# A change to a kernel

A Trainium2 kernel in raw Bass. Each change is traced through the code before it is run; then its result is given, and at the end why.

## The inputs

From the reference program:

~~~python
kernel_name = 'mk_adaln_attn_ffn_d2_seqx_r4_5018b5'
~~~

The reference program's inputs, by name, type and shape:

~~~text
x: float32 [8, 256, 256]
cond_1024: float32 [8, 256]
L0_cond_Wx: float32 [256, 1024]
L0_cond_Wh: float32 [256, 1024]
L0_cond_b: float32 [1024]
L0_attn_Wq: float32 [256, 256]
L0_attn_Wk: float32 [256, 256]
L0_attn_Wv: float32 [256, 256]
L0_attn_Wo: float32 [256, 256]
L0_cond2_Wx: float32 [256, 256]
L0_cond2_Wh: float32 [256, 256]
L0_cond2_b: float32 [256]
L0_ffn_Wm: float32 [256, 256]
L0_ffn_bm: float32 [256]
L0_ffn_expert_emb: float32 [32, 16]
L0_ffn_W1: float32 [16, 32, 128]
L0_ffn_b1: float32 [16, 128]
L0_ffn_W2: float32 [16, 128, 32]
L0_ffn_b2: float32 [16, 32]
L0_ffn_Wo: float32 [256, 256]
L0_ffn_bo: float32 [256]
L1_cond_Wx: float32 [256, 1024]
L1_cond_Wh: float32 [256, 1024]
L1_cond_b: float32 [1024]
L1_attn_Wq: float32 [256, 256]
L1_attn_bq: float32 [256]
L1_attn_Wk: float32 [256, 256]
L1_attn_bk: float32 [256]
L1_attn_Wv: float32 [256, 2048]
L1_attn_bv: float32 [2048]
L1_attn_gamma: float32 [256]
L1_attn_beta: float32 [256]
L1_cond2_W_z: float32 [256, 256]
L1_cond2_U_z: float32 [256, 256]
L1_cond2_C_z: float32 [256, 256]
L1_cond2_b_z: float32 [256]
L1_cond2_W_r: float32 [256, 256]
L1_cond2_U_r: float32 [256, 256]
L1_cond2_C_r: float32 [256, 256]
L1_cond2_b_r: float32 [256]
L1_cond2_W: float32 [256, 256]
L1_cond2_U: float32 [256, 256]
L1_cond2_C: float32 [256, 256]
L1_cond2_b: float32 [256]
L1_ffn_Wg: float32 [8, 256]
L1_ffn_routing_bias: float32 [8]
L1_ffn_W1: float32 [8, 682, 256]
L1_ffn_W2: float32 [8, 682, 256]
L1_ffn_W3: float32 [8, 256, 682]
L1_ffn_Ws1: float32 [682, 256]
L1_ffn_Ws2: float32 [682, 256]
L1_ffn_Ws3: float32 [256, 682]
~~~

## The kernel

This version passes the check below. Parts that the changes do not touch are left out, as marked.

~~~python
import math
from contextlib import ExitStack
from dataclasses import dataclass
import numpy as np
import concourse.bass as bass
from concourse import mybir
F32 = mybir.dt.float32
F16 = mybir.dt.float16
U32 = mybir.dt.uint32
ALU = mybir.AluOpType
ACT = mybir.ActivationFunctionType
AX_X = mybir.AxisListType.X
# ... lines 13 to 16 left out
KT = D // P
C = 16
CW = C * B
HALF = CW // 2
QS = 4
# ... lines 22 to 25 left out
S = 64.0
# ... lines 27 to 47 left out
    return (routes if slot in (6, 8, 9, 10, 11, 14, 15) else attends if slot in (0, 2, 3, 4, 5, 7) else
            emits if slot == 1 else lambda i: False)
Z_AT = {k: n for n, k in enumerate((i, slot) for i in range(NI) for slot in range(C) if z_uses(slot)(i))}
# ... lines 51 to 55 left out
def split_matmul(pe, out, w, x, start, last=False):
    ins = None
    for k in range(KT):
        for wp, xp in ((0, 0), (1, 0), (0, 1)):
            ins = pe.matmul(out, w[wp](k), x[xp](k), start=start, stop=last and k == KT - 1 and xp == 1,
                            skip_group_check=True)
            start = False
    return ins
def pipeline_one(nc, t, xs, hs1, x2d, late, qkv):
    with ExitStack() as ctx:
        def sb(name, shape, dt=F32):
            return ctx.enter_context(nc.sbuf_tensor(name, shape, dt))
        def sem(name):
            return ctx.enter_context(nc.semaphore(name))
# ... lines 70 to 193 left out
        def cols(hi, lo, a, b):
            return (lambda k: hi[:, k, a:b], lambda k: lo[:, k, a:b])
# ... lines 196 to 210 left out
        loaded_const, rest_in, e_in, rest_hi, rest_lo, rest_row, row2_sent = (
            sem("s_" + n) for n in ("const", "rest", "e", "hi", "lo", "row", "row2"))
# ... lines 213 to 244 left out
        with ExitStack() as st:
            def stage(name, shape):
                return st.enter_context(nc.sbuf_tensor("st_" + name, shape, F32))
# ... lines 248 to 284 left out
            def _(act):
# ... lines 286 to 290 left out
                for src, hi, _lo, f in jobs():
                    act.activation(hi, src, ACT.Copy, scale=f).then_inc(hi_done, 1)
# ... lines 293 to 298 left out
            def _(dve):
# ... lines 300 to 305 left out
                for n, (src, hi, lo, f) in enumerate(jobs()):
                    dve.wait_ge(hi_done, n + 1)
                    dve.scalar_tensor_tensor(out=lo, in0=src, scalar=f, in1=hi, op0=ALU.mult,
                                             op1=ALU.subtract).then_inc(lo_done, 1)
                for n, (a, b, f) in enumerate(bias_jobs()):
# ... lines 311 to 317 left out
                for j, hist in enumerate((c_hh, c_hl)):
# ... lines 319 to 327 left out
        l_hi, l_32, l_lo = (sem("l_" + n) for n in ("hi", "32", "lo"))
        c_pe, c_hi, c_32, c_lo = (sem("c_" + n) for n in ("pe", "hi", "32", "lo"))
# ... lines 330 to 341 left out
        pre_a, pre_q, pre_g, v_sum, prep_hi, prep_lo, prep_set, row_in, rows_out = (
            sem("p_" + n) for n in ("a", "q", "g", "v_sum", "hi", "lo", "set", "row_in", "rows_out"))
        n_mean, n_d, n_sq, n_var, n_va, n_sqrt, n_root, n_diag, n_spread, n_x, n_hi, n_lo = (
            sem("n_" + n) for n in ("mean", "d", "sq", "var", "va", "sqrt", "root", "diag", "spread", "x", "hi", "lo"))
# ... lines 346 to 348 left out
        def gate_block(ae, j, par):
            return lg_b[par][j * 32:(j + 1) * 32, :, ae, :]
        def columns(w, k, j):
            return w[:, k, j * 256:(j + 1) * 256]
        def project_quad(pe, name, ae, quad, par, xh, xl, fresh):
            r = slice(quad * QW, (quad + 1) * QW)
            o = NB[name + "_b"][0]
            for k in range(KT):
                for w, x in ((w_hi, xh), (w_lo, xh), (w_hi, xl)):
                    for j in range(4):
                        pe.matmul(gate_block(ae, j, par), x[:, k, r], columns(w[name + "_wx"], k, j),
                                  start=fresh and k == 0 and w is w_hi and x is xh, stop=False,
                                  skip_group_check=True, tile_position=(0, j * 32))
            for j in range(4):
                last = pe.matmul(gate_block(ae, j, par), ones2[:, 0:QW], brow[:, o + j * 256:o + (j + 1) * 256],
                                 start=False, stop=False, skip_group_check=True, tile_position=(0, j * 32))
            return last
        def project_c(pe):
            for m in range(KT):
                pe.matmul(g_c[:, :, m, :], bias("c_b", m), ones2[:, :], start=(m == 0), stop=False,
                          skip_group_check=True)
                last = split_matmul(pe, g_c[:, :, m, :], wh("c_wx", m), cols(x1_h, x1_l, 0, CW), False)
# ... lines 371 to 398 left out
        with ExitStack() as st:
# ... lines 400 to 408 left out
            def _(pe):
                for par in range(2):
                    for j in range(4):
                        pe.matmul(lg_b[par][:, j, :, :], x1_h[:, 0, :], x1_h[:, 0, :], start=(j == 0), stop=True,
                                  skip_group_check=True)
# ... lines 414 to 421 left out
        def _(sp):
# ... lines 423 to 428 left out
            for g, n in enumerate("zrh"):
# ... lines 430 to 437 left out
            for i in range(LAG, NI):
# ... lines 439 to 446 left out
                elif i == NCH + 1:
                    sp.wait_ge(v_sum, NSV + 1)
                    sp.dma_start(bv_dram.rearrange("(p k) -> p k", p=P), s_bv[:, :]).then_inc(row_in, 16)
                    for g, n in enumerate("zrh"):
# ... lines 451 to 462 left out
        def _(pe):
            def lstm_step(i, slot):
                n = i * C + slot
                par, u = slot // QS % 2, slot % QS
                on = [(0, "a_wh")] * (i < NCH) + [(1, "e_wh")] * (n >= FIRST_STEP["e"])
                pe.wait_ge(l_hi, n)
                for w, part in ((w_hi, 0), (w_lo, 0), (w_hi, 1)):
                    if part == 1:
                        pe.wait_ge(l_lo, n)
                    for ae, name in on:
                        for k in range(KT):
                            for j in range(4):
                                last = pe.matmul(gate_block(ae, j, par), lh[:, part, ae, k, u, :],
                                                 columns(w[name], k, j), start=False, stop=(part == 1 and k == KT - 1),
                                                 skip_group_check=True, tile_position=(0, j * 32))
                last.then_inc(l_pe, 1)
            def project_steps(i, slot):
                a_next = i < NCH and slot in (1, 5, 9, 13) and not (i == NCH - 1 and slot == 13)
                e_next = LAG <= i < NI and slot in (3, 6, 10, 14)
                par = (slot // QS + 1) % 2
                if a_next or e_next:
                    pe.wait_ge(l_turn, i * C + slot // QS * QS)
                if a_next:
                    if slot == 13:
                        pe.wait_ge(x_split, 3 * (i + 1))
                    project_quad(pe, "a", 0, (slot // QS + 1) % QS, par, x_h, x_l, True)
                if e_next:
# ... lines 490 to 492 left out
                    project_quad(pe, "e", 1, slot // QS, par, x2_h, x2_l, not a_before)
            def rnn_step(i, slot):
# ... lines 495 to 501 left out
                for m in range(KT):
                    for k in range(KT):
                        for wt in (w_hi, w_lo):
                            pe.matmul(g_c[:, s, m, :], wt["c_wh"][:, k, m * P:(m + 1) * P],
                                      c_hh[:, k, prev:prev + B], start=False, stop=False, skip_group_check=True)
                pe.wait_ge(c_lo, n)
                for m in range(KT):
                    for k in range(KT):
                        last = pe.matmul(g_c[:, s, m, :], w_hi["c_wh"][:, k, m * P:(m + 1) * P],
                                         c_hl[:, k, prev:prev + B], start=False, stop=(k == KT - 1),
                                         skip_group_check=True)
                last.then_inc(c_pe, 1)
            def misc(i, slot):
# ... lines 515 to 517 left out
                if slot == 0:
                    pe.wait_ge(ac_copied, 2 * i)
                    for j, n in enumerate(("wq", "wk")):
                        for m in range(KT):
                            o = (2 * j + m) * P
                            last = split_matmul(pe, z[:, o:o + P], wh(n, m), cols(ac_h, ac_l, 0, CW),
                                                start=(o == 0), last=True)
                elif slot == 1:
                    pe.wait_ge(om_split, i - LAG + 1)
                    for m in range(KT):
                        o = z[:, m * P:(m + 1) * P]
                        pe.matmul(o, bias("f_bo", m), ones2[:, :], start=(m == 0), stop=False,
                                  skip_group_check=True)
                        last = split_matmul(pe, o, wh("f_wo", m), cols(om_h, om_l, 0, CW), False, last=True)
                elif 2 <= slot <= 5:
                    r = 32 * (slot - 2)
                    for q in range(4):
                        last = pe.matmul(z[:, q * CW:(q + 1) * CW], k32[r:r + 32, q % 2, q // 2, :],
                                         q32[r:r + 32, q // 2, :], start=(q == 0), stop=True, skip_group_check=True,
                                         tile_position=(r, 0))
                elif slot == 7:
                    pe.wait_ge(at_split, 2 * i)
                    for m in range(KT):
                        last = split_matmul(pe, z[:, m * P:(m + 1) * P], wh("wo", m), cols(at_h, at_l, 0, CW),
                                            start=(m == 0), last=True)
                elif slot in (6, 9):
                    r = slice(0, HALF) if slot == 6 else slice(HALF, CW)
                    pe.wait_ge(c_lo, (i - 2) * C + (C // 2 if slot == 6 else C))
                    for m in range(KT):
                        o = z[:, m * HALF:(m + 1) * HALF]
                        pe.matmul(o, bias("f_bm", m), ones2[:, 0:HALF], start=(m == 0), stop=False,
                                  skip_group_check=True)
                        last = split_matmul(pe, o, wh("f_wm", m), (lambda k: c_hh[:, k, r], lambda k: c_hl[:, k, r]),
                                            False, last=True)
                elif slot in (8, 10):
                    for h in range(NH):
                        for part, tk in enumerate((tk_h, tk_l)):
                            last = pe.matmul(z[:, h * HALF:(h + 1) * HALF], copies[:, part, h % 4, :], tk[:, h // 4, :],
                                             start=(h == 0 and part == 0), stop=(part == 1), skip_group_check=True)
                elif slot == 11:
                    for h in range(NH):
                        last = pe.matmul(z[:, h * E1:(h + 1) * E1], tst[:, i % 2, h, :], es[:, :],
                                         start=(h == 0), stop=True, skip_group_check=True)
                elif slot == 14:
                    pe.wait_ge(route, ROUTE * (i - 1))
                    last = pe.matmul(z[:, 0:P], wts[:, :, :].rearrange("p h e -> p (h e)"), ident[:, :],
                                     is_transpose=True, start=True, stop=True, skip_group_check=True)
                elif slot == 15:
                    for m in range(KT):
                        for b2, wt in ((b2_hi, wt_h), (b2_lo, wt_h), (b2_hi, wt_l)):
                            last = pe.matmul(z[:, m * P:(m + 1) * P], b2[:, m * P:(m + 1) * P], wt[:, :],
                                             start=(m == 0 and b2 is b2_hi and wt is wt_h), stop=(wt is wt_l),
                                             skip_group_check=True)
# ... lines 571 to 581 left out
            def spread(i, slot):
# ... lines 583 to 591 left out
                for k in range(KT):
                    for wt in (wt_h, wt_l):
                        last = pe.matmul(gp[:, k, :], sel[:, n % E1, k, :], wt[:, :], start=(k == 0 and wt is wt_h),
                                         stop=(wt is wt_l), skip_group_check=True)
                last.then_inc(gp_full, 1)
            def values(i, slot):
                if i > 1:
                    pe.wait_ge(nd_read, 2 * (i - 1))
                split_matmul(pe, gp[:, KT:2 * KT, :].rearrange("p k n -> p (k n)"),
# ... lines 601 to 603 left out
            def sums(i, m):
# ... lines 605 to 608 left out
                for part in range(2):
                    for e in range(2):
                        for j in range(4):
                            w = v_pad[:, 4 * m + j, e, :] if part == 0 else ones_pad[:, e, :]
                            h = 2 * j + e
                            last = pe.matmul(gp[j * 32:(j + 1) * 32, KT + part, :], w, sw[:, h // 4, h % 4, :],
                                             start=(e == 0), stop=(e == 1), skip_group_check=True,
                                             tile_position=(0, j * 32))
                last.then_inc(nd_full, 1)
            def w2(i, slot):
# ... lines 619 to 624 left out
                for q in range(4):
                    last = pe.matmul(yo[q * HD:(q + 1) * HD, :, :], w2f[:, n % E1, :], tok[:, :, q, :], start=True,
                                     stop=True, skip_group_check=True, tile_position=(0, q * HD))
# ... lines 628 to 639 left out
            def norm_var(u):
# ... lines 641 to 644 left out
                for j in range(n):
                    for k in range(KT):
                        last = pe.matmul(xy[1][:, c + j:c + j + 1], sq[u % 2][:, k, j * CW:(j + 1) * CW],
                                         mean_w[:, 0:1], start=(c + j == 0 and k == 0), stop=(k == KT - 1),
                                         skip_group_check=True)
# ... lines 650 to 657 left out
            def condition(m):
# ... lines 659 to 662 left out
                pe.matmul(o, s_gb[0:1, m * P:(m + 1) * P], s_one[0:1, :], start=(m == 0), stop=False,
                          skip_group_check=True)
                for k in range(KT):
                    last = pe.matmul(o, s_c[:, k, m * P:(m + 1) * P], s_cz[:, k, :], start=False, stop=(k == KT - 1),
                                     skip_group_check=True)
# ... lines 668 to 705 left out
        def _(act):
# ... lines 707 to 784 left out
            def rest_high(i, slot):
# ... lines 786 to 792 left out
                src, hi, _lo, f = rest[n]
                act.activation(hi, src, ACT.Copy, scale=f).then_inc(rest_hi, 1)
# ... lines 795 to 797 left out
            def split_high(i, slot):
# ... lines 799 to 811 left out
                src, hi, _lo, f = split[n]
                act.activation(hi, src, ACT.Copy, scale=f).then_inc(prep_hi, 1)
# ... lines 814 to 879 left out
        def _(dve):
# ... lines 881 to 1038 left out
            def rest_low(i, slot):
# ... lines 1040 to 1043 left out
                src, hi, lo, f = rest[n]
                dve.wait_ge(rest_hi, n + 1 + min(n, nb))
                if lo is not None:
                    dve.scalar_tensor_tensor(out=lo, in0=src, scalar=f, in1=hi, op0=ALU.mult,
                                             op1=ALU.subtract).then_inc(rest_lo, 1)
                else:
                    for a in (HD, 3 * HD):
                        dve.scalar_tensor_tensor(out=hi[a:a + HD], in0=src[a:a + HD], scalar=f, in1=hi[a:a + HD],
# ... lines 1052 to 1057 left out
            def prepare(i, slot):
# ... lines 1059 to 1074 left out
                if m is not None:
                    src, hi, lo, f = split[m]
                    dve.wait_ge(prep_hi, m + 1)
                    dve.scalar_tensor_tensor(out=lo, in0=src, scalar=f, in1=hi, op0=ALU.mult,
# ... lines 1079 to 1187 left out
NT = FULL + EA // PACK
GM = 3
NG = NT // GM
NEG = NCH * NG
STEPS3 = NCH * C
REM = FULL // GM
# ... lines 1194 to 1202 left out
def attention_two(nc, t, hs1, attd, x2d, m12_h, m12_l, late, qkv, att_sent, m3_staged):
    with ExitStack() as ctx:
        def sb(name, shape, dt=F32):
            return ctx.enter_context(nc.sbuf_tensor(name, shape, dt))
        def sem(name):
            return ctx.enter_context(nc.semaphore(name))
# ... lines 1209 to 1241 left out
        def _(pool):
            THIRD = NT // 3
# ... lines 1244 to 1253 left out
            for n, (m, k, u) in enumerate(work):
                hi, lo = (v[:, m, k, u * THIRD:(u + 1) * THIRD, :] for v in (m12_h, m12_l))
# ... lines 1256 to 1259 left out
                pool.tensor_copy(hi, w).then_inc(m_split, 1)
                pool.wait_ge(m_split, 3 * n + 2)
                pool.tensor_tensor(lo, w, hi, ALU.subtract).then_inc(m_split, 1)
# ... lines 1263 to 1266 left out
        def _(sp):
            rows = attd[0:B * T * D].rearrange("(b h s p j) -> b p h s j", h=NH, s=TT, p=P, j=HV)
            for b in range(B):
                if b == B - 1:
# ... lines 1271 to 1273 left out
                    for n in range(4):
                        sp.dma_start(down_piece(hs1, n), t["m_w3"][:, GM * n:GM * (n + 1), :]).then_inc(m3_staged[n], 16)
# ... lines 1276 to 1286 left out
        def _(pe):
            def project(b, j, half):
                bank = pj_bank(b, j)
                if half == 0 and b > 0:
                    pe.wait_ge(pj_lo, 3 * b + j)
                o = bank[:, half, :]
                r = slice(half * P, (half + 1) * P)
                every = slice(0, T)
                if j < 2:
                    n = "qk"[j]
                    pe.matmul(o, brow[:, j * D + half * P:j * D + (half + 1) * P], ones2[:, :], start=(half == 0),
                              stop=False, skip_group_check=True)
                    last = split_matmul(pe, o, (lambda k: w_hi[n][:, k, r], lambda k: w_lo[n][:, k, r]),
                                        (lambda k: xn(k, 0, b, every), lambda k: xn(k, 1, b, every)), False, last=True)
                else:
                    pe.matmul(o, ones2[:, 0:P], brow[:, 2 * D:3 * D], start=(half == 0), stop=False,
                              skip_group_check=True)
                    last = split_matmul(pe, o, (lambda k: xn(k, 0, b, r), lambda k: xn(k, 1, b, r)),
# ... lines 1305 to 1308 left out
            def scores(p):
# ... lines 1310 to 1317 left out
                for s_ in range(TT):
                    for q, k in ((qh, kh), (ql, kh), (qh, kl)):
                        for e in range(2):
                            r0 = r + e * DK
                            last = pe.matmul(sc[2 * (p % 2) + e][:, s_, :], q[r0:r0 + DK, m, s_ * P:(s_ + 1) * P],
                                             k[r0:r0 + DK, m, :], start=(s_ == 0 and k is kh and q is qh),
                                             stop=(k is kl), skip_group_check=True, tile_position=(r0, 0))
                last.then_inc(sc_pe, 1)
            def turn(g):
# ... lines 1327 to 1330 left out
                for s_ in range(TT):
                    for u in range(TT):
                        last = pe.matmul(pt[g % 2][:, u, s_ * P:(s_ + 1) * P], prob[:, g % 2, s_, u * P:(u + 1) * P],
                                         ident[:, :], is_transpose=True, start=first, stop=True,
                                         skip_group_check=True)
                        first = False
                last.then_inc(t_pe, 1)
            def values(g):
# ... lines 1339 to 1347 left out
                for s_ in range(TT):
                    o = po[:, h, s_, :]
                    for u in range(TT):
                        for pp, vp in ((pt_h, vh), (pt_h, vl), (pt_l, vh)):
                            last = pe.matmul(o, pp[:, g % 2, u, s_ * P:(s_ + 1) * P], vp[:, u, h * HV:(h + 1) * HV],
                                             start=(h == 0 and s_ == 0 and u == 0 and pp is pt_h and vp is vh),
                                             stop=(u == TT - 1 and pp is pt_l), skip_group_check=True)
# ... lines 1355 to 1372 left out
            for k in range(KT):
                last = pe.matmul(xps[:, k * P:(k + 1) * P], rooms["attr"][:, k * P:(k + 1) * P], ident[:, :],
                                 is_transpose=True, start=(k == 0), stop=True, skip_group_check=True)
# ... lines 1376 to 1415 left out
        def _(dve):
            def projected(b, j):
                dve.wait_ge(pj_hi, 3 * b + j + 1)
                hi, lo = ((q_h, q_l), (k_h, k_l), (v_h, v_l))[j]
                dve.scalar_tensor_tensor(out=lo[b % 2][:, :, :], in0=pj_bank(b, j)[:, :, :], scalar=PJ_SCALE[j],
                                         in1=hi[b % 2][:, :, :], op0=ALU.mult, op1=ALU.subtract).then_inc(pj_lo, 1)
# ... lines 1422 to 1472 left out
            dve.tensor_tensor(x0.rearrange("p k (t b) -> p k t b", b=B),
                              xps.rearrange("p (k b t) -> p k t b", k=KT, b=B),
                              rooms["x2r"].rearrange("p k (t b) -> p k t b", b=B), ALU.add).then_inc(x_out, 1)
            dve.wait_ge(x_out, 1)
            dve.tensor_copy(gx_h, x0).then_inc(x_out, 1)
            dve.wait_ge(x_out, 2)
            dve.tensor_tensor(gx_l, x0, gx_h, ALU.subtract).then_inc(x_out, 1)
def carve(qkv):
    room = qkv.xn[:, :, :].rearrange("p k n -> p (k n)")
    f16 = {"g_h": [2, 2, KT, CW], "gx_h": [KT, CW], "gx_l": [KT, CW], "a_h": [2, GM * CW],
           "a_l": [2, GM * CW]}
    f32 = {"attr": [D], "x2r": [KT, CW], "outc": [KT, CW], "uw": [GM * CW], "wb": [GM * CW], "acc": [D]}
    homes, taken = {}, 0
    for sizes, width in ((f16, 1), (f32, 2)):
        for n, shape in sizes.items():
            a, taken = taken, taken + math.prod(shape) * width
            ap = room[:, a:taken] if width == 1 else room[:, a:taken].bitcast(F32)
            names = "abcd"[:len(shape)]
            homes[n] = ap.rearrange(f"p ({' '.join(names)}) -> p {' '.join(names)}", **dict(zip(names, shape)))
    return homes
def down_piece(arena, n):
    j = n % 4
    return arena[:, j // 2, (6 + 6 * (j % 2)) * CW:(12 + 6 * (j % 2)) * CW].rearrange("p (e d) -> p e d", d=D)
def tile_expert(tile):
    return min(tile // HFULL, E2)
LAST_TILE = [(e + 1) * HFULL - 1 for e in range(E2)] + [NT - 1]
DONE_AT = {LAST_TILE[e] // GM: e for e in range(EA)}
def z3_uses(i):
    return ([0] * (1 <= i <= NCH) + [3] * (2 <= i <= NCH + 1) + [6] * (i + 1 < NCH) + [8, 10] * (1 <= i <= NCH))
Z3_AT = {k: n for n, k in enumerate((i, slot) for i in range(NCH + 2) for slot in z3_uses(i))}
def pipeline_two(nc, t, arena, attd, x2d, m12_h, m12_l, late, qkv, att_sent, m3_staged, out):
    with ExitStack() as ctx:
        def sb(name, shape, dt=F32):
            return ctx.enter_context(nc.sbuf_tensor(name, shape, dt))
        def sem(name):
            return ctx.enter_context(nc.semaphore(name))
        m3_h, m3_l = sb("m3_h", [P, NT, D], F16), sb("m3_l", [P, NT, D], F16)
        gx_w, gu_w, wg, vt_h, vt_l = late.gx_w, late.gu_w, late.wg, late.vt_h, late.vt_l
        rrow, ones2, ident_h, own, iota = late.rrow, late.ones2, late.ident_h, late.own, late.iota
        ident = qkv.ident
        th, a32 = (qkv.w[:, 3 * j:3 * j + 3].rearrange("p j k n -> p (j k n)").bitcast(F32)
                   .rearrange("p (u n) -> p u n", u=2) for j in range(2))
        def x3(c):
            return arena[:, :, c * CW:(c + 1) * CW]
        rooms = carve(qkv)
        g_h, gx_h, gx_l, attr, x2r, outc, uw, wb, a_h, a_l, acc = (
            rooms[n] for n in ("g_h", "gx_h", "gx_l", "attr", "x2r", "outc", "uw", "wb", "a_h", "a_l", "acc"))
        g_hh, g_hl = g_h[:, 0], g_h[:, 1]
        zr, zr_sum = sb("zr", [P, 32]), sb("zr_sum", [P, 32])
        cand, cand_sum = sb("cand", [P, 16]), sb("cand_sum", [P, 16])
        zeros = sb("zeros", [P, 6 * B])
        h32 = sb("h32", [P, 16])
        rh32 = sb("rh32", [P, 16])
        rh = sb("rh", [P, 2, KT, B], F16)
        zc, zm = sb("zc", [P, 16]), sb("zm", [P, 16])
        lg = sb("lg3", [P, E2])
        m8 = sb("m83", [P, 8])
        i8 = sb("i83", [P, 8], U32)
        idf = sb("idf3", [P, TOP2])
        eq = sb("eq", [P, E2, TOP2])
        rt = sb("rt3", [P, 7, E2])
        sm = sb("sm3", [P, 3])
        wts = sb("wts3", [P, EA])
        wt_h, wt_l = sb("wt3_h", [EA, P], F16), sb("wt3_l", [EA, P], F16)
        g_b = [ctx.enter_context(nc.psum_tensor(f"g_b{h}", [P, 512], F32)) for h in range(2)]
        p1 = [ctx.enter_context(nc.psum_tensor(f"p1{h}", [P, 512], F32)) for h in range(2)]
        p2 = [ctx.enter_context(nc.psum_tensor(f"p2{h}", [P, 512], F32)) for h in range(2)]
        po = ctx.enter_context(nc.psum_tensor("po3", [P, 2, D], F32))
        z = ctx.enter_context(nc.psum_tensor("z3", [P, 512], F32))
        zr_pe, zr_added, zr_act, u_pe, u_added, u_act, low_clear = (
            sem(n) for n in ("zr_pe", "zr_added", "zr_act", "u_pe", "u_added", "u_act", "low_clear"))
        rh_hi, rh_32, rh_lo, z_parts, z_mix, h_new, h_hi, h_lo = (
            sem(n) for n in ("rh_hi", "rh_32", "rh_lo", "z_parts", "z_mix", "h_new", "h_hi3", "h_lo3"))
        hid_pe, th_act, uw_done, a_done, a_hi, a_lo, w3_pe, po_free = (
            sem(n) for n in ("hid_pe", "th_act", "uw_done", "a_done", "a_hi3", "a_lo3", "w3_pe", "po_free"))
        z_full, z_free = sem("z_full3"), sem("z_free3")
        route, tanh_done, wt_hi = (sem(n) for n in ("route3", "tanh3", "wt_hi3"))
        x3_done, x3_split, out_done = (sem(n) for n in ("x3_done", "x3_split", "out_done"))
        m3_hi, m3_lo = sem("m3_hi_done"), sem("m3_lo_done")
        rows_in, out_sent = sem("rows_in"), sem("out_sent")
# ... lines 1553 to 1558 stand in the diff
        def with_low(slot, m, n):
            main = gates(slot, m, n)
            step = GATES - slot % 8 * 6 * B
            return bass.AP(tensor=main.tensor, offset=main.offset, ap=[list(main.ap[0]), [step, 2], [1, n * B]])
        def steps():
            return [(i, slot) for i in range(NCH + 2) for slot in range(C if i <= NCH else 4)]
        def group(i, slot, lag):
            n = (i - 1) * NG + slot - lag
            return n if 0 <= n < NEG else None
        def scans(i):
            return i < NCH
        def summed(n):
            return n // NG * EA + sum(g < n % NG for g in DONE_AT)
        def project_half(pe, half):
            first = True
            for m in range(6):
                o = g_b[half][:, 0:GATES].rearrange("p (s m b) -> p s m b", m=6, b=B)[:, :, m, :]
                for v in (vt_h, vt_l):
                    pe.matmul(o, ident_h[:, :], v[:, m, :].unsqueeze(1).to_broadcast([P, 8, B]), start=first,
                              stop=False, skip_group_check=True)
                    first = False
                w = (lambda k, m=m: gx_w[0][:, k, m * P:(m + 1) * P], lambda k, m=m: gx_w[1][:, k, m * P:(m + 1) * P])
                r = slice(half * HALF, (half + 1) * HALF)
                last = split_matmul(pe, o, w, (lambda k: gx_h[:, k, r], lambda k: gx_l[:, k, r]), False)
            return last
        def piece(n):
            tiles = slice(GM * n, GM * (n + 1))
            return down_piece(arena, n), m3_h[:, tiles, :], m3_l[:, tiles, :]
        def load_row(queue, c, b, done):
            o = c * (C * D) + b * T * D
            queue.dma_start(attr[b * C:(b + 1) * C, :],
                            attd[o:o + C * D].rearrange("(t d) -> t d", d=D)).then_inc(done, 16)
        def load_x2(queue, c, done):
            queue.dma_start(x2r[:, :, :], x2d[:, :, (c + LAG) * CW:(c + LAG + 1) * CW]).then_inc(done, 16)
        def load_piece(queue, n):
            queue.dma_start(piece(n)[0], t["m_w3"][:, GM * n:GM * (n + 1), :]).then_inc(m3_staged[n % 4], 16)
        def load_rows(sp, c, done):
            for b in range(B):
                load_row(sp, c, b, done)
            load_x2(sp, c, done)
        def turn_rows(pe):
            for k in range(KT):
                last = pe.matmul(z[:, k * P:(k + 1) * P], attr[:, k * P:(k + 1) * P], ident[:, :], is_transpose=True,
                                 start=(k == 0), stop=True, skip_group_check=True)
            return last
        def add_rows(dve, dst):
            return dve.tensor_tensor(dst.rearrange("p k (t b) -> p k t b", b=B),
                                     z[:, 0:D].rearrange("p (k b t) -> p k t b", k=KT, b=B),
                                     x2r[:, :, :].rearrange("p k (t b) -> p k t b", b=B), ALU.add)
        with ExitStack() as st:
            cleared = st.enter_context(nc.semaphore("f_cleared"))
            block = st.enter_context(nc.Block())
            @block.gpsimd
            def _(pool):
                for tl in (g_hh, g_hl):
                    pool.memset(tl[:, 1, :, CW - B:CW], 0.0)
                pool.memset(h32[:, :], 0.0)
                pool.memset(zeros[:, :], 0.0)
                pool.memset(wts[:, 0:E2], 0.0)
                pool.memset(wts[:, E2:EA], 1.0 / S).then_inc(cleared, 1)
            @block.tensor
            def _(pe):
                project_half(pe, 0)
        block = ctx.enter_context(nc.Block())
        @block.sync
        def _(sp):
            sp.wait_ge(att_sent, 16 * TT * B)
            load_rows(sp, 1, rows_in)
            for n in range(4, NG):
                sp.wait_ge(m3_lo, 2 * (n - 3))
                load_piece(sp, n)
            for c in range(2, NCH):
                sp.wait_ge(x3_done, c - 1)
                load_rows(sp, c, rows_in)
                if c >= 3:
                    sp.wait_ge(out_done, c - 2)
                    sp.dma_start(out[:, :, (c - 3) * CW:(c - 2) * CW], outc[:, :, :]).then_inc(out_sent, 16)
            for c in range(NCH - 3, NCH):
                sp.wait_ge(out_done, c + 1)
                sp.dma_start(out[:, :, c * CW:(c + 1) * CW], outc[:, :, :]).then_inc(out_sent, 16)
            sp.wait_ge(out_sent, 16 * NCH)
        @block.tensor
        def _(pe):
# ... lines 1642 to 1658 stand in the diff
                        last = pe.matmul(with_low(slot, m, 1), gu_w[0][:, k, m * P:(m + 1) * P], g_h[:, :, par, k, r],
                                         start=False, stop=(k == KT - 1), skip_group_check=True)
                last.then_inc(zr_pe, 1)
            def candidate(i, slot):
                n = i * C + slot
                pe.wait_ge(rh_hi, n + 1)
                for m in (4, 5):
                    for k in range(KT):
                        pe.matmul(gates(slot, m, 1), gu_w[1][:, k, m * P:(m + 1) * P], rh[:, 0, k, :],
                                  start=False, stop=False, skip_group_check=True)
                pe.wait_ge(rh_lo, n + 1)
                for m in (4, 5):
                    for k in range(KT):
# ... lines 1672 to 1693 stand in the diff
                    return
                pe.wait_ge(a_hi, n + 1)
                pe.wait_ge(a_lo, n + 1)
                if summed(n) > 0:
                    pe.wait_ge(po_free, summed(n))
                for j in range(GM):
                    tl = n % NG * GM + j
                    e = tile_expert(tl)
                    first, end = tl == 0 or tile_expert(tl - 1) != e, tl == LAST_TILE[e]
                    r = slice(j * CW, (j + 1) * CW)
                    half = (n // NG * EA + e) % 2
                    for x, w in ((a_h, m3_h), (a_h, m3_l), (a_l, m3_h)):
                        last = pe.matmul(po[:, half, :], x[:, n % 2, r], w[:, tl, :],
                                         start=(first and x is a_h and w is m3_h), stop=(end and x is a_l),
                                         skip_group_check=True)
                last.then_inc(w3_pe, 1)
            def misc(i, slot):
                if (i, slot) not in Z3_AT:
                    return
                if Z3_AT[i, slot] > 0:
                    pe.wait_ge(z_free, Z3_AT[i, slot])
                if slot == 0:
                    par = (i - 1) % 2
                    pe.wait_ge(h_lo, i * C)
                    pe.matmul(z[:, 0:E2], ones2[0:2, :], rrow[0:2, :], start=True, stop=False, skip_group_check=True)
                    last = split_matmul(pe, z[:, 0:E2], (lambda k: g_hh[:, par, k, :], lambda k: g_hl[:, par, k, :]),
                                        (lambda k: wg[0][:, k, :], lambda k: wg[1][:, k, :]), False, last=True)
                elif slot == 3:
                    pe.wait_ge(po_free, EA * (i - 1))
                    for k in range(KT):
                        last = pe.matmul(z[:, k * P:(k + 1) * P], acc[:, k * P:(k + 1) * P], ident[:, :],
                                         is_transpose=True, start=(k == 0), stop=True, skip_group_check=True)
                elif slot == 6:
                    pe.wait_ge(rows_in, RIN * (i + 1))
                    last = turn_rows(pe)
                elif slot == 8:
                    pe.wait_ge(route, NR * i)
                    last = pe.matmul(z[0:EA, 0:P], wts[:, :], ident[:, :], is_transpose=True, start=True, stop=True,
                                     skip_group_check=True)
                elif slot == 10:
                    for j in range(GM):
                        for wt in (wt_h, wt_l):
                            last = pe.matmul(z[:, j * P:(j + 1) * P], own[:, j, :], wt[:, :],
# ... lines 1737 to 1744 stand in the diff
                        project_half(pe, 1)
                    if slot == 12 and scans(i + 1):
                        pe.wait_ge(x3_split, 2 * (i + 1))
# ... lines 1748 to 1756 stand in the diff
        @block.scalar
        def _(act):
            def reset_gates(i, slot):
                act.wait_ge(zr_added, i * C + slot + 1)
                act.activation(zr[:, :], zr_sum[:, :], ACT.Tanh, scale=0.5 / S).then_inc(zr_act, 1)
            def candidate(i, slot):
                act.wait_ge(u_added, i * C + slot + 1)
                act.activation(cand[:, :], cand_sum[:, :], ACT.Tanh, scale=1.0 / S).then_inc(u_act, 1)
                act.activation(g_b[slot // 8][:, GATES:GATES + 6 * B], zeros[:, :], ACT.Copy).then_inc(low_clear, 1)
            def high(i, slot):
                n = group(i, slot, 1)
                if n is None:
                    return
                act.wait_ge(a_done, n + 1)
                if n >= 2:
                    act.wait_ge(w3_pe, n - 1)
                act.activation(a_h[:, n % 2, :], a32[:, n % 2, :], ACT.Copy).then_inc(a_hi, 1)
            def silu(i, slot):
                n = group(i, slot, 0)
                if n is None:
                    return
                act.wait_ge(hid_pe, n + 1)
                if n >= 2:
                    act.wait_ge(a_done, n - 1)
                act.activation(th[:, n % 2, :], p1[n % 2][:, 0:GM * CW], ACT.Silu, scale=1.0 / S).then_inc(th_act, 1)
            act.activation(cand[:, 0:1], wts[:, 0:1], ACT.Silu)
            for i, slot in steps():
                if scans(i):
                    reset_gates(i, slot)
                high(i, slot)
                if i == 0:
                    act.wait_ge(m3_staged[slot % 4], 16 * (slot // 4 + 1))
                    staged, hi, _lo = piece(slot)
                    act.activation(hi, staged, ACT.Copy, scale=S).then_inc(m3_hi, 1)
                if slot == 8 and 1 <= i <= NCH:
                    act.wait_ge(z_full, Z3_AT[i, slot] + 1)
                    act.activation(wt_h[:, :], z[0:EA, 0:P], ACT.Copy, scale=S).then_inc(wt_hi, 1)
                if scans(i):
                    candidate(i, slot)
                silu(i, slot)
                if slot == 1 and 1 <= i <= NCH:
                    act.wait_ge(route, NR * (i - 1) + 2)
                    act.activation(rt[:, 1, :], rt[:, 0, :], ACT.Tanh, scale=0.5).then_inc(tanh_done, 1)
                if slot == 10 and 1 <= i <= NCH:
                    act.wait_ge(z_full, Z3_AT[i, slot] + 1)
                    if i > 1:
                        act.wait_ge(uw_done, i - 1)
                    act.activation(wb[:, :], z[:, 0:GM * CW], ACT.Copy).then_inc(z_free, 1)
        @block.vector
        def _(dve):
            def swiglu(i, slot):
                n = group(i, slot, 1)
                if n is None:
                    return
                weighted = n % NG == REM
                dve.wait_ge(th_act, n + 1)
                if weighted:
                    dve.wait_ge(z_free, Z3_AT[n // NG + 1, 10] + 1)
                    dve.tensor_tensor(uw[:, :], th[:, n % 2, :], wb[:, :], ALU.mult).then_inc(uw_done, 1)
                    dve.wait_ge(uw_done, n // NG + 1)
                if n >= 2:
                    dve.wait_ge(a_lo, n - 1)
                dve.scalar_tensor_tensor(out=a32[:, n % 2, :], in0=uw[:, :] if weighted else th[:, n % 2, :],
                                         scalar=1.0 / S, in1=p2[n % 2][:, 0:GM * CW], op0=ALU.mult,
                                         op1=ALU.mult).then_inc(a_done, 1)
            def low(i, slot):
                n = group(i, slot, 1)
                if n is None:
                    return
                dve.wait_ge(a_hi, n + 1)
                dve.tensor_tensor(a_l[:, n % 2, :], a32[:, n % 2, :], a_h[:, n % 2, :], ALU.subtract).then_inc(a_lo, 1)
            def add_expert(i, slot):
                n = group(i, slot, 3)
                if n is None or n % NG not in DONE_AT:
                    return
                e = DONE_AT[n % NG]
                k = n // NG * EA + e
                dve.wait_ge(w3_pe, n + 1)
                if k > 0:
                    dve.wait_ge(po_free, k)
# ... lines 1837 to 1929 left out
            def new_state(i, slot):
# ... lines 1931 to 1936 left out
                hh, hl = (g[:, i % 2, :, slot * B:(slot + 1) * B] for g in (g_hh, g_hl))
# ... lines 1938 to 1943 left out
                dve.tensor_tensor(hl, h32[:, :].rearrange(kb, b=B), hh, ALU.subtract).then_inc(h_lo, 1)
            def m3_low(n, half):
# ... lines 1946 to 1948 left out
                staged, hi, lo = piece(n)
                dve.scalar_tensor_tensor(out=lo[:, :, r], in0=staged[:, :, r], scalar=S, in1=hi[:, :, r], op0=ALU.mult,
                                         op1=ALU.subtract).then_inc(m3_lo, 1)
            for i, slot in steps():
                if scans(i):
                    reset_sum(i, slot)
                swiglu(i, slot)
                if scans(i):
# ... lines 1957 to 1959 left out
                if scans(i):
# ... lines 1961 to 1967 left out
                if scans(i):
# ... lines 1969 to 1995 left out
def build_kernel(nc, t, out):
    x2d = nc.dram_tensor("x2_dram", (P, KT, (NI + 2) * CW), F32).ap()
    attd = nc.dram_tensor("attention_dram", ((B * T + 2 * C) * D,), F32).ap()
    with nc.sbuf_tensor("hs1", [P, KT, (NI + 1) * CW + B], F32) as hs1, ExitStack() as ctx:
        def sb(name, shape, dt=F16):
            return ctx.enter_context(nc.sbuf_tensor(name, shape, dt))
        gxu_w = sb("gxu_w", [P, 4, KT, G3])
        late = LateWeights(gx_w=[gxu_w[:, p] for p in range(2)], gu_w=[gxu_w[:, 2 + p] for p in range(2)],
# ... lines 2004 to 2007 left out
                           own=sb("own", [EA, GM, P]), iota=sb("iota3", [P, E2, TOP2], F32))
        qkv_w = sb("qkv_w", [P, 6, KT, D])
        qkv = AttentionWeights(w=qkv_w, w_hi={n: qkv_w[:, j] for j, n in enumerate("qkv")},
                               w_lo={n: qkv_w[:, 3 + j] for j, n in enumerate("qkv")}, xn=sb("xn", [P, 2 * KT, T * B]),
# ... lines 2012 to 2014 left out
        m12_h, m12_l = sb("m12_h", [P, 2, KT, NT, P]), sb("m12_l", [P, 2, KT, NT, P])
        att_sent = ctx.enter_context(nc.semaphore("att_sent"))
        m3_staged = [ctx.enter_context(nc.semaphore(f"m3_staged{j}")) for j in range(4)]
        attention_two(nc, t, hs1, attd, x2d, m12_h, m12_l, late, qkv, att_sent, m3_staged)
        pipeline_two(nc, t, hs1, attd, x2d, m12_h, m12_l, late, qkv, att_sent, m3_staged, out)
def _layout(d):
# ... lines 2021 to 2030 left out
    hidden = lambda r, s: np.ascontiguousarray(tiles(np.concatenate([d[r], d[s][None]])).transpose(2, 0, 1))
    down = np.concatenate([d["L1_ffn_W3"], d["L1_ffn_Ws3"][None]]).transpose(0, 2, 1)
    owner = np.arange(P) // HREM
    return {
# ... lines 2035 to 2049 left out
        "m_w1": hidden("L1_ffn_W1", "L1_ffn_Ws1"), "m_w2": hidden("L1_ffn_W2", "L1_ffn_Ws2"),
        "m_w3": np.ascontiguousarray(tiles(down).transpose(1, 0, 2)),
        "k_own": np.ascontiguousarray(
            (np.arange(EA)[:, None, None] == (np.arange(GM)[:, None] * PACK + owner[None])[None])
# ... lines 2054 to 2083 left out
~~~

## The check

Each version is built for the chip and then run in the instruction-level simulator with its race detector on. The run must end, and the outputs must be finite and agree with the reference within bounds. A version can fail by a data race, a semaphore race, a deadlock, NaN or inf, wrong values, a read of memory that it has not written, or a refusal by the build. The simulator fills memory that was never written with NaN and refuses most reads of bytes that still belong to an earlier tile. The race detector takes semaphore waits and drains, with what follows from them, as order. Queue order serves between TensorE's matmuls and transposes, except in the row-tile case below; on another engine it does not order a compute instruction's write after an earlier compute instruction's read, whatever the distance. It also counts as data races, when nothing orders them, two engines on one PSUM bank and 32-partition quadrant, reads included; two matmuls from different row tiles of one tiling mode into one bank and quadrant; and two Pool instructions in which different Q7 cores both read or both write the same 16 partitions, the cores being counted from each operand's start partition. A wait on an engine's compute instruction covers its earlier compute instructions. Most reads of SBUF or PSUM bytes last written under another tensor's name are refused, padding included.

## Change 1, to the kernel above

~~~diff
--- before.py
+++ after.py
@@ -1553,6 +1553,7 @@
         RIN = 16 * (B + 1)
         NR = 13
         GATES = 8 * 6 * B
+        HIDDEN, BEFORE, AFTER = 2 * GM * KT * 3, 4, 6
         def gates(slot, m, n):
             o = (slot % 8 * 6 + m) * B
             return g_b[slot // 8][:, o:o + n * B]
@@ -1642,17 +1643,20 @@
             def state_at(i, slot):
                 par, prev = (i % 2, slot - 1) if slot else ((i + 1) % 2, C - 1)
                 return par, slice(prev * B, (prev + 1) * B)
-            def zr_gates(i, slot):
+            def zr_low_weights(i, slot):
                 n = i * C + slot
                 par, r = state_at(i, slot)
                 if n > 0:
                     pe.wait_ge(h_hi, n)
-                    pe.wait_ge(low_clear, n)
                 for m in range(4):
                     for k in range(KT):
                         pe.matmul(gates(slot, m, 1), gu_w[1][:, k, m * P:(m + 1) * P], g_h[:, 0, par, k, r],
                                   start=False, stop=False, skip_group_check=True)
+            def zr_high_weights(i, slot):
+                n = i * C + slot
+                par, r = state_at(i, slot)
                 if n > 0:
+                    pe.wait_ge(low_clear, n)
                     pe.wait_ge(h_lo, n)
                 for m in range(4):
                     for k in range(KT):
@@ -1672,22 +1676,24 @@
                         last = pe.matmul(with_low(slot, m, 1), gu_w[0][:, k, m * P:(m + 1) * P], rh[:, :, k, :],
                                          start=False, stop=(k == KT - 1), skip_group_check=True)
                 last.then_inc(u_pe, 1)
-            def hidden(i, slot):
+            def hidden(i, slot, lo, hi):
                 n = group(i, slot, 0)
-                if n is None:
+                if n is None or lo == hi:
                     return
                 par = (i - 1) % 2
-                if slot == 0:
-                    pe.wait_ge(h_lo, i * C)
-                if n >= 2:
-                    pe.wait_ge(a_done, n - 1)
-                for mat, bank in enumerate((p1[n % 2], p2[n % 2])):
-                    for j in range(GM):
-                        w = (lambda k: m12_h[:, mat, k, GM * slot + j, :], lambda k: m12_l[:, mat, k, GM * slot + j, :])
-                        last = split_matmul(pe, bank[:, j * CW:(j + 1) * CW], w,
-                                            (lambda k: g_hh[:, par, k, :], lambda k: g_hl[:, par, k, :]), j == 0,
-                                            last=True)
-                last.then_inc(hid_pe, 1)
+                if lo == 0:
+                    if slot == 0:
+                        pe.wait_ge(h_lo, i * C)
+                    if n >= 2:
+                        pe.wait_ge(a_done, n - 1)
+                banks = p1[n % 2], p2[n % 2]
+                for q in range(lo, hi):
+                    mat, j, k, term = q // 18, q // 6 % GM, q // 3 % KT, q % 3
+                    w, g = (m12_h, m12_l, m12_h)[term], (g_hh, g_hh, g_hl)[term]
+                    last = pe.matmul(banks[mat][:, j * CW:(j + 1) * CW], w[:, mat, k, GM * slot + j, :], g[:, par, k, :],
+                                     start=(q % 18 == 0), stop=(q % 6 == 5), skip_group_check=True)
+                if hi == HIDDEN:
+                    last.then_inc(hid_pe, 1)
             def down(i, slot):
                 n = group(i, slot, 2)
                 if n is None:
@@ -1737,8 +1743,11 @@
                                              start=(j == 0 and wt is wt_h), stop=(wt is wt_l), skip_group_check=True)
                 last.then_inc(z_full, 1)
             for i, slot in steps():
+                before, after = (BEFORE if slot else 0, AFTER) if scans(i) else (0, 0)
                 if scans(i):
-                    zr_gates(i, slot)
+                    zr_low_weights(i, slot)
+                    hidden(i, slot, 0, before)
+                    zr_high_weights(i, slot)
                     if slot == 2:
                         if i > 0:
                             pe.wait_ge(low_clear, i * C)
@@ -1748,9 +1757,10 @@
                         pe.wait_ge(low_clear, i * C + 8)
                         project_half(pe, 0)
                 misc(i, slot)
-                hidden(i, slot)
+                hidden(i, slot, before, HIDDEN - after)
                 if scans(i):
                     candidate(i, slot)
+                hidden(i, slot, HIDDEN - after, HIDDEN)
                 if (i, slot) == (1, 2):
                     pe.wait_ge(m3_lo, 2 * NG)
                 down(i, slot)
~~~

### Trace

1. The diff, hunk by hunk.
 - Hunk 1 adds `HIDDEN, BEFORE, AFTER = 2 * GM * KT * 3, 4, 6`, constants only.
 - Hunk 2 splits `zr_gates` into `zr_low_weights` (waits `h_hi`; writes `g_b[slot // 8]`) and `zr_high_weights` (waits `low_clear`, `h_lo`; same bank). The `low_clear` wait moves from ahead of the low-weight matmuls to behind them.
 - Hunk 3 turns `hidden` into a range over q, touching `p1`, `p2`, `m12_h`, `m12_l`, `g_hh`, `g_hl`, `hid_pe`, `a_done`, `h_lo`.
 - Hunk 4 calls zr_low, the first part of hidden, then zr_high.
 - Hunk 5 places the rest of hidden around `candidate`.

2. Sizes. `h32` is [P, 16] and is viewed as KT by B. `attr` fills its rows in B blocks of C = 16 and is transposed against `ident`, which spans P = 128, so B = 8, CW = 128, HALF = 64 and KT = 2. GATES = 8·6·8 = 384, and the low columns are 384..431. Each `g_b[h]` is [P, 512] F32, 2 KiB per partition, exactly one bank. The gates of slots 0..7 and the low columns therefore share the bank of `g_b[0]`; slots 8..15 share that of `g_b[1]`.

3. HIDDEN = 2·3·2·3 = 36. Does the q arithmetic reproduce the old nest?
 - q = 0: mat 0, j 0, k 0, m12_h with g_hh, start.
 - q = 1: m12_l with g_hh. q = 2: m12_h with g_hl. q = 3: k 1, m12_h.
 - q = 5: stop, the old `last and k == KT - 1 and xp == 1`.
 - q = 17: j 2, k 1, stop. q = 18: mat 1, start on the p2 bank. q = 35: the last one, stop.
 Order, flags and operands match. The direct `w[:, mat, k, GM * slot + j, :]` is the old lambda's slice, and `g[:, par, k, :]` is [P, CW]. Operands remain fp16 SBUF with an F32 PSUM output of 128 columns.

4. Do the ranges cover 0..36 exactly once, with one increment?
 - Scanning slot > 0: 0..4, 4..30, 30..36; `hi == HIDDEN` holds only in the third.
 - Slot 0: the first call has lo == hi == 0 and returns; then 0..30 and 30..36. `lo == 0` still performs the `h_lo` wait.
 - Non-scanning i: 0..36 increments, and 36..36 returns.
 At i = 0 `group` returns None, so nothing is issued. The `hid_pe` count is intact. Other matmuls between the parts go to `g_b` or `z`, whose zero regions are other banks, so the open p1/p2 groups keep their bits.

5. Can the earlier `a_done` wait block the loop? At PE step (1, 5), n = 5 and `pe.wait_ge(a_done, n - 1)` needs 4, the swiglu of group 3. DVE runs that at (1, 4), after `reset_sum`, and it needs `th_act` 4 from the ACT silu of step (1, 3). That needs `hid_pe` 4, issued by PE at the end of its hidden in step 3. All of these lie before step 5 on PE. The silu of step 5 comes after ACT's `candidate`, and PE issues its last hidden part after its own `candidate`, so that order agrees too. The weighted group's extra wait is on `z_free` from slot 10 of the same group cycle, and PE's `misc` for that is issued without needing this swiglu. No cycle appears in the printed lines.

6. Do the hidden reads of `g_hh` collide with a later state write? The reads at i use parity (i-1)%2; `new_state` writes that parity again only at i + 1. That write follows the candidate matmuls of (i+1, 0), queued on PE behind the last hidden part of (i, 15). A wait on an engine's compute instruction covers its earlier compute instructions, so this is ordered.

7. Now the moved wait. ACT's `candidate` writes
 `act.activation(cand..., ACT.Tanh, ...).then_inc(u_act, 1)` and then
 `act.activation(g_b[slot // 8][:, GATES:GATES + 6 * B], zeros[:, :], ACT.Copy).then_inc(low_clear, 1)`.
 For i = 0, slot 0 this is an ACT write to bank `g_b[0]`, columns 384..431, all 128 partitions; `low_clear` becomes 1 at completion.

8. PE at (0, 1), n = 1, now performs only `pe.wait_ge(h_hi, n)` before `pe.matmul(gates(slot, m, 1), gu_w[1]..., g_h[:, 0, par, k, r], ...)`. `gates(1, 0, 1)` starts at (1·6 + 0)·8 = 48, columns 48..55 of `g_b[0]`. The columns are disjoint from 384..431, but bank and quadrants are equal. The PSUM page of the Trainium skill says that any two of TensorE, ScalarE and VectorE in one bank and 32-partition quadrant collide even on disjoint columns, so the columns do not save it. The `low_clear` wait comes only in `zr_high_weights`, after these 8 matmuls.

9. Does `h_hi` = 1 imply the clear has finished? The only printed blocks of the second pipeline are sync, tensor, scalar and vector. The scalar block is printed whole and never increments `h_hi`; the tensor lines that touch it only wait. The state is made by DVE's `new_state`, whose `hl` comes from `h32` and `hh`. The new state needs `cand`, announced by `u_act`. That increment belongs to the tanh, ahead of the copy, so waiting on it covers the tanh and not the later copy. The DVE lines that raise `h_hi` are left out; no printed line makes DVE wait on `low_clear`.

10. Could another wait cover it sideways? After the clear of step 0, ACT's next printed signals at i = 0 come from step 1: `zr_act`, which needs `zr_pe` of step 1, and then `m3_hi`. Both follow the matmuls in question. `silu` and `high` are empty at i = 0. PE's own step 0 tail, `down`, returns for a None group. In a middle trip (1, 5), `a_hi` comes from `high`, ahead of `candidate` in ACT's step, so it gives no order to the clear of step 4 either.

11. Which steps are exposed? Slot 8 and slot 0 move to the other bank from the preceding clear, and so escape it. Slots 1..7 and 9..15 meet the same bank. The first part of hidden sits after zr_low, so it does not separate the pair either.

12. The remaining low-column accesses: `with_low` in `zr_high_weights` follows `low_clear` and is safe; `project_half` keeps its own `low_clear` waits at slots 2 and 12.

13. Weighing. The hidden split is exact and live, and nothing in it moves values. The low-weight matmuls of a step now write the bank that ACT's zeroing copy of the previous step writes, with only `h_hi`, derived from the earlier `u_act`, between them. The detector judges by semaphore order, so timing does not excuse the pair. It is first met at (0, 1) on `g_b[0]`. The forecast is a data race by PSUM bank conflict; the one reservation is the unseen DVE lines.

Verdict before the run: it fails with a data race (chance of passing: 7 in 100).

### Result

The version failed with a data race.

~~~text
PsumBankConflict: PSUM bank conflict (core 0): PE WRITE(g_b0) and the earlier Activation WRITE(g_b0) both use PSUM bank 0, partitions 0-31, and nothing orders them: the earlier instruction is Activation instruction #2488 and engine PE is only synchronized with Activation instructions through #2487.
Prior Instruction I-67685 : ACT Activation out=[dt.float32@g_b0_set+384:[[512, 128], [1, 48]]] in=[dt.float32@zeros_set:[[48, 128], [1, 48]], 0, 1, 0] func=ActivationFunctionType.Copy  update:S[low_clear]++1
Current Instruction I-45765 :  PE Matmult wait:S[h_hi3]>=1 out=[dt.float32@g_b0_set+48:[[512, 128], [1, 8]]] in=[dt.float16@xn_set:[[8192, 128], [1, 8]], dt.float16@gxu_w_set+4608:[[6144, 128], [1, 128]]] start_tensor_calc=False stop_tensor_calc=False tile_size=(128, 128) tile_position=(0, 0) 
~~~

## Trying a fix

Steps 7 to 9 found it: Activation #2488 is the zeroing copy at `g_b0` +384 that raises `low_clear`. PE's matmul at +48, waiting only `h_hi3` >= 1, knows ACT through #2487. The wait moved into `zr_high_weights` must again precede the low-weight matmuls; the split of `hidden` can stay.

~~~diff
--- before.py
+++ after.py
@@ -1649,4 +1649,5 @@
                 if n > 0:
                     pe.wait_ge(h_hi, n)
+                    pe.wait_ge(low_clear, n)
                 for m in range(4):
                     for k in range(KT):
@@ -1657,5 +1658,4 @@
                 par, r = state_at(i, slot)
                 if n > 0:
-                    pe.wait_ge(low_clear, n)
                     pe.wait_ge(h_lo, n)
                 for m in range(4):
~~~

Each step's first write to `g_b` now follows all earlier clears, and `with_low` inherits that order. The wait depends only on the previous step's candidate, as in the passing kernel, so no cycle or new count arises. The split hidden groups keep their flags, operands and separate banks. The remaining risk is a second fault in the earlier `a_done` wait, hidden until now; the traced chain behind that wait ends in earlier PE steps, so a pass is expected. Chance of passing: 94 in 100.

The patched version passed the check.

The pass confirms that waiting for `low_clear` ahead of the low-weight matmuls orders every bank access the check objected to, and that the earlier `a_done` wait does not block the loop; the patched version was not run on a chip. It cures the fault and keeps the split of `hidden`. It gives up the overlap of those matmuls with ACT's clear of the previous step. No other printed place needs the same mending.

## Why change 1 failed

The deciding rule is the check's: two engines on one PSUM bank and 32-partition quadrant must be ordered, disjoint columns or not. The PSUM page of the Trainium skill agrees. Before the change, the wait for `low_clear` stood ahead of the low-weight matmuls and protected them.

A chip could be harmed as well: by that page an overlap raises `PSUM_COLLISION` and a colliding ScalarE write is mostly dropped, so stale low columns could reach the sums. Whether the two overlap in time on a chip was not tested.

The trace in hindsight. Steps 7 to 9 decided it. Step 9 is false in "The only printed blocks of the second pipeline are sync, tensor, scalar and vector": an `@block.gpsimd` block and an earlier `@block.tensor` block with `project_half(pe, 0)` are printed too. Neither raises `h_hi`, so its conclusion stands. Step 9 also rested on the left-out DVE lines; the message settles that doubt for (0, 1). Step 10 takes the chain from `zr_pe` to `zr_act` partly through left-out `reset_sum` lines. Step 12's list of low-column accesses is off: PE's `candidate` also uses `with_low`, and `project_half` writes only columns `0:GATES`; neither touches the verdict. The patched version keeps the split of `hidden` and passes, which agrees with steps 3 to 6.

To carry over. When a semaphore wait is moved past matmuls, check every matmul it leaves ahead of it by PSUM bank and quadrant, not by column. A wait that derives from an ACT instruction does not cover the ACT instruction issued right after it.
